# A change to a kernel

A Trainium2 kernel in raw Bass. Each change is traced through the code before it is run; then its result is given, and at the end why.

## The inputs

From the reference program:

~~~python
kernel_name = 'mk_xattn_ffn_d1_seqx_r8_90b915'
~~~

The reference program's inputs, by name, type and shape:

~~~text
x: float32 [2, 512, 128]
ctx_1024: float32 [2, 77, 128]
L0_xattn_Wq: float32 [128, 128]
L0_xattn_bq: float32 [128]
L0_xattn_Wk: float32 [128, 128]
L0_xattn_bk: float32 [128]
L0_xattn_Wv: float32 [128, 128]
L0_xattn_bv: float32 [128]
L0_xattn_Wo: float32 [128, 128]
L0_xattn_bo: float32 [128]
L0_ffn_switch_w: float32 [128, 8]
L0_ffn_switch_b: float32 [8]
L0_ffn_w1: float32 [8, 128, 512]
L0_ffn_b1: float32 [8, 512]
L0_ffn_w2: float32 [8, 512, 128]
L0_ffn_b2: float32 [8, 128]
~~~

## The kernel

This version passes the check below.

~~~python
from contextlib import ExitStack
import numpy as np
import concourse.bass as bass
from concourse import mybir
P = 128
B, S, D = 2, 512, 128
SK = 77
H, DH = 16, 8
E, F = 8, 512
NTOK = B * S
C = NTOK // P
CB = S // P
G = 4
GD = D // G
HG = H // G
KT = 3
KR = -(-HG * SK // KT)
KC = KT * KR
FC = F // P
NX = C - 1
NT = E + NX
W1, W2 = 0, F
WB = 2 * F
WCOLS = 2 * F + FC
MEAN, RSTD, PROB, TOK = D, D + 1, D + 2, D + 3
ROW = D + 4
EPS = 1e-5
AHEAD = 2
LEAD = 3
KW, KB, QB, IDENT = 0, D, D + G, D + G + 1
KMASK = IDENT + P
KSIGN = KMASK + HG
CTX = KSIGN + 1
NFIRST = CTX + B * SK
QW, VW, OW, RW = 0, D, 2 * D, 3 * D
NSECOND = 3 * D + E
VMASK = 0
DESC = VMASK + KT * P
TRI = DESC + E
JUMP = TRI + E * E
BASE = JUMP + E
TILE_NO = BASE + E
NCONST = TILE_NO + NX
TILES_PER = (1 - 2.0 ** -12) / P
ROUND = 1.5 * 2.0 ** 23
def first_constants():
    p = np.arange(P)
    t = np.zeros((P, P + HG + 1), np.float32)
    t[:, 0:P] = np.eye(P)
    for h in range(HG):
        t[:, P + h] = (p % GD) // DH == h
    t[:, P + HG] = -((p // GD) % 2)
    return t
def constants():
    t = np.zeros((P, NCONST), np.float32)
    p = np.arange(P)
    for k in range(KT):
        for r in range(KR):
            key = k * KR + r
            if key < HG * SK:
                t[r, VMASK + k * P:VMASK + (k + 1) * P] = (p % GD) // DH == key // SK
    e = np.arange(E)
    t[:, DESC:DESC + E] = E - e
    t[:, TRI:TRI + E * E] = P * (e[None, :] < e[:, None]).reshape(-1)
    t[:, JUMP:JUMP + E] = (E - 1) * P - P * e
    t[:, BASE:BASE + E] = P * e
    t[:, TILE_NO:TILE_NO + NX] = P * np.arange(NX)
    return t
def build_program(nc, x, w_first, w_second, rows_1, const, weights, b2, out):
    F32, F32R, BF16, I32 = mybir.dt.float32, mybir.dt.float32r, mybir.dt.bfloat16, mybir.dt.int32
    ALU, ACT, AX = mybir.AluOpType, mybir.ActivationFunctionType, mybir.AxisListType.X
    ctx = ExitStack()
    with ctx:
        def sb(name, shape, dt=F32):
            return ctx.enter_context(nc.sbuf_tensor(name, shape, dt))
        def sem(name):
            return ctx.enter_context(nc.semaphore(name))
        x_sb = sb("x_sb", [P, C, D])
        w1st = sb("w1st", [P, NFIRST])
        w2nd = sb("w2nd", [P, NSECOND])
        cst = sb("cst", [P, NCONST])
        brow = sb("brow", [P, 2 * D + E])
        wkrep = sb("wkrep", [P, G, 4, GD])
        ctxrep = sb("ctxrep", [P, B, KC])
        bvm = sb("bvm", [KR, KT, P])
        sel = sb("sel", [P, 2, G, 4, GD], F32R)
        tri_bf = sb("tri_bf", [P, 2 * P], BF16)
        heat = sb("heat", [P, 512], BF16)
        mean_w = sb("mean_w", [P, P])
        rw_c = sb("rw_c", [P, E])
        half = sb("half", [P, C])
        warm = sb("warm", [P, 2])
        stats = sb("stats", [P, C, 6])
        ln1 = sb("ln1", [P, C, 2])
        var_eps = sb("var_eps", [P, C])
        rstd1 = sb("rstd1", [P, C])
        xn = sb("xn", [P, C, D])
        xnT = sb("xnT", [P, B, S])
        q_part = sb("q_part", [P, B, 2, S], F32R)
        q_stack = sb("q_stack", [P, B, G, S], F32R)
        kf = sb("kf", [P, G, B * SK])
        kpart = sb("kpart", [P, G, B * SK], F32R)
        kblk = sb("kblk", [P, B, G, KC], F32R)
        vtmp = sb("vtmp", [KR, B, KT * P])
        vblk = sb("vblk", [KR, B, KT, P])
        attT = sb("attT", [P, B, S])
        rows = sb("rows", [P, C, ROW])
        logit = sb("logit", [P, C, E])
        lmax = sb("lmax", [P, C])
        lsub = sb("lsub", [P, C, E])
        sig = sb("sig", [P, 2, C, E])
        lexp = sb("lexp", [P, C, E])
        lsum = sb("lsum", [P, C])
        eq = sb("eq", [P, C, E])
        first = sb("first", [P, C])
        chosen = sb("chosen", [P, C, E], BF16)
        rounded = sb("rounded", [P, B, E])
        extra = sb("extra", [P, B, E])
        before = sb("before", [P, E, E])
        opened = sb("opened", [P, B, E])
        total = sb("total", [P, 1])
        jump = sb("jump", [P, B, E])
        thresh1 = sb("thresh1", [P, E])
        round1 = sb("round1", [P, E])
        adjust = sb("adjust", [P, E])
        slot8 = sb("slot8", [P, C, E])
        late = sb("late", [P, CB, E])
        slot = sb("slot", [P, C], I32)
        upto = sb("upto", [1, B, E])
        cmp_t = sb("cmp_t", [1, B, NX, E])
        owner_f = sb("owner_f", [1, B, NX])
        owner_s = sb("owner_s", [1, NX])
        owner = sb("owner", [1, NX], I32)
        blank = sb("blank", [P, ROW])
        shared = sb("shared", [P, B * KT * G * S])
        probs = shared[0:KR, :].rearrange("p (b t g s) -> p b t g s", b=B, t=KT, g=G)
        srow, sxn, sxnT, y_sb, o_sb = (
            shared[:, NT * at:NT * (at + n)].rearrange("p (i n) -> p i n", i=NT)
            for at, n in ((0, ROW), (ROW, D), (ROW + D, P), (ROW + D + P, D), (ROW + 2 * D + P, D)))
        hT = shared[:, NT * (ROW + 3 * D + P):NT * (ROW + 3 * D + P) + 3 * F].rearrange("p (i n) -> p i n", i=3)
        w_sb = sb("w_sb", [P, NT, WCOLS])
        b2_sb = sb("b2_sb", [P, NT, D])
        pair = [ctx.enter_context(nc.psum_tensor(f"pair{i}", [P, 2, 512], F32)) for i in range(2)]
        bank = [ctx.enter_context(nc.psum_tensor(f"bank{i}", [P, 512], F32)) for i in range(4)]
        k_ps, v_ps = pair
        xT_ps = [bank[0], bank[1]]
        q_ps = bank[2]
        stack_ps = [bank[0], bank[3]]
        att_ps = [bank[1], bank[2]]
        y_ps = [[bank[0][:, c * D:(c + 1) * D] for c in range(CB)],
                [t[:, 0:D] for t in (bank[3], bank[1], pair[0][:, 0, :], pair[0][:, 1, :])]]
        x1T_ps = [[bank[3][:, c * P:(c + 1) * P] for c in range(CB)],
                  [t[:, 0:P] for t in (pair[1][:, 0, :], pair[1][:, 1, :], bank[3], bank[1])]]
        logit_ps = [bank[1], bank[2]]
        rank_bank = [bank[0], pair[0][:, 0, :]]
        rank_ps = [t[:, 0:CB * E].rearrange("p (c e) -> p c e", c=CB) for t in rank_bank]
        count_ps = [t[:, CB * E:CB * E + E] for t in rank_bank]
        mean_ps = pair[1][:, 1, KT * P:KT * P + E]
        h_ps = [pair[1][:, 0, :], pair[1][:, 1, :]]
        t_ps = [bank[0], bank[1]]
        f_ps = [bank[2], bank[3]]
        slots_dram = nc.dram_tensor("slots_dram", (NT * P, ROW), F32).ap()
        x_in = [sem(f"x_in{b}") for b in range(B)]
        first_in, second_in, cst_in, brow_in = sem("first_in"), sem("second_in"), sem("cst_in"), sem("brow_in")
        w_in, wx_in, b2_in = sem("w_in"), sem("wx_in"), sem("b2_in")
        blank_ok, blanked, stored = sem("blank_ok"), sem("blanked"), sem("stored")
        sent = [sem("sent"), sem("sent_last")]
        srow_in = [sem(f"srow_in{i}") for i in range(3)]
        pool_step, dve_step = sem("pool_step"), sem("dve_step")
        half_ok, heat_ok, ones_ok, sel_zero, tok_ok = (sem("half_ok"), sem("heat_ok"), sem("ones_ok"), sem("sel_zero"),
                                                       sem("tok_ok"))
        wkrep_ok, ctxrep_ok, bvm_ok, tri_ok, sel_ok = (sem("wkrep_ok"), sem("ctxrep_ok"), sem("bvm_ok"),
                                                       sem("tri_ok"), sem("sel_ok"))
        rw_ok = sem("rw_ok")
        aggr_ok, rstd_ok, xn_ok, xT_ok, xT_copied = (sem("aggr_ok"), sem("rstd_ok"), sem("xn_ok"),
                                                     sem("xT_ok"), sem("xT_copied"))
        xb_ok = sem("xb_ok")
        k_ok, kpart_ok, kblk_ok, v_ok, v_read, vblk_ok = (sem("k_ok"), sem("kpart_ok"), sem("kblk_ok"),
                                                          sem("v_ok"), sem("v_read"), sem("vblk_ok"))
        q_ok, qhi_ok, qlo_ok, stack_ok = sem("q_ok"), sem("qhi_ok"), sem("qlo_ok"), sem("stack_ok")
        stacked = [sem(f"stacked{i}") for i in range(2)]
        score_ok, prob_ok, att_ok, att_copied = sem("score_ok"), sem("prob_ok"), sem("att_ok"), sem("att_copied")
        y_ok, x1_ok, aggr2_ok, rstd2_ok = sem("y_ok"), sem("x1_ok"), sem("aggr2_ok"), sem("rstd2_ok")
        x1T_ok, x1T_copied, logit_ok, logit_read = sem("x1T_ok"), sem("x1T_copied"), sem("logit_ok"), sem("logit_read")
        lsub_ok, sig_ok, chosen_ok, rank_ok, rank_read = (sem("lsub_ok"), sem("sig_ok"), sem("chosen_ok"),
                                                          sem("rank_ok"), sem("rank_read"))
        slot_ok, owner_ok, prob_row_ok = sem("slot_ok"), sem("owner_ok"), sem("prob_row_ok")
        sxn_ok, sT_ok, sT_copied, h_ok, gelu_ok, f_ok, f_read, o_ok = (
            sem("sxn_ok"), sem("sT_ok"), sem("sT_copied"), sem("h_ok"), sem("gelu_ok"), sem("f_ok"),
            sem("f_read"), sem("o_ok"))
        units = [(0, t, pr) for pr in range(2) for t in range(KT)] + [(1, t, pr) for t in range(KT) for pr in range(2)]
        ATT_AFTER = {(b, t): 1 + max(n for n, u in enumerate(units) if u[:2] == (b, t)) for b in range(B) for t in range(KT)}
        ACT_STACKS = (0, 2)
        srow_parts = [(0, 2), (2, 5), (5, NT)]
        block = ctx.enter_context(nc.Block())
        @block.sync
        def _(sp):
            xv = x.rearrange("(c p) d -> p c d", p=P)
            sp.dma_start(x_sb[:, 0:CB, :], xv[:, 0:CB, :]).then_inc(x_in[0], 16)
            sp.dma_start(w2nd[:], w_second).then_inc(second_in, 16)
            sp.dma_start(x_sb[:, CB:C, :], xv[:, CB:C, :]).then_inc(x_in[1], 16)
            sp.dma_start(cst[:], const).then_inc(cst_in, 16)
            sp.dma_start(brow[:], rows_1.to_broadcast([P, 2 * D + E])).then_inc(brow_in, 16)
            sp.wait_ge(blank_ok, 2)
            sp.dma_start(slots_dram.rearrange("(n p) r -> p n r", p=P), blank[:].unsqueeze(1).to_broadcast([P, NT, ROW])
                         ).then_inc(blanked, 16)
            for e in range(0, E, 2):
                sp.dma_start(w_sb[:, e:e + 2, :], weights[e:e + 2].rearrange("e p n -> p e n")).then_inc(w_in, 16)
            sp.dma_start(b2_sb[:, 0:E, :], b2.rearrange("e d -> (e d)").unsqueeze(0).to_broadcast([P, E * D])
                         .rearrange("p (e d) -> p e d", e=E)).then_inc(b2_in, 16)
            sp.wait_ge(sent[0], 16 * (CB + 1))
            sp.wait_ge(sent[1], 16 * (CB - 1))
            for i, (a, z) in enumerate(srow_parts):
                sp.dma_start(srow[:, a:z, :], slots_dram[a * P:z * P, :].rearrange("(n p) r -> p n r", p=P)
                             ).then_inc(srow_in[i], 16)
            sp.wait_ge(owner_ok, 1)
            for i in range(NX):
                e = sp.value_load(owner[0:1, i:i + 1], min_val=0, max_val=E - 1)
                sp.dma_start(w_sb[:, E + i, :], weights[bass.ds(e, 1)].rearrange("e p n -> p (e n)")).then_inc(wx_in, 16)
                sp.dma_start(b2_sb[:, E + i, :], b2[bass.ds(e, 1)].to_broadcast([P, D])).then_inc(wx_in, 16)
        @block.gpsimd
        def _(pool):
            gp = nc.gpsimd
            gp.memset(heat[:], -0.5).then_inc(heat_ok, 1)
            gp.memset(half[:], -0.5).then_inc(half_ok, 1)
            gp.memset(ctxrep[:, :, HG * SK:KC], 0.0).then_inc(ctxrep_ok, 1)
            gp.memset(sel[:].bitcast(F32), 0.0).then_inc(sel_zero, 1)
            gp.memset(blank[:], 0.0).then_inc(blank_ok, 1)
            pool.wait_ge(blank_ok, 1)
            gp.memset(blank[:, TOK:TOK + 1].bitcast(I32), NTOK).then_inc(blank_ok, 1)
            gp.iota(rows[:, :, TOK:TOK + 1].bitcast(I32).rearrange("p c o -> p (c o)"), pattern=[[P, C]], base=0,
                    channel_multiplier=1).then_inc(tok_ok, 1)
            gp.memset(mean_w[:], 1.0 / D).then_inc(ones_ok, 1)
            gp.memset(kblk[:, :, :, HG * SK:KC].bitcast(F32), 0.0).then_inc(kblk_ok, 1)
            gp.memset(tri_bf[:], 1.0).then_inc(tri_ok, 1)
            for b in range(B):
                cs = slice(b * CB, (b + 1) * CB)
                pool.wait_ge(aggr_ok, b + 1)
                gp.tensor_scalar(var_eps[:, cs], ln1[:, cs, 1], EPS, None, ALU.add).then_inc(pool_step, 1)
                pool.wait_ge(pool_step, b + 1)
                if b == 0:
                    pool.wait_ge(half_ok, 1)
                gp.tensor_tensor(rstd1[:, cs], var_eps[:, cs], half[:, cs], ALU.pow).then_inc(rstd_ok, 1)
            pool.wait_ge(tri_ok, 1)
            gp.affine_select(out=tri_bf[:, 0:P], in_=tri_bf[:, 0:P], compare_op=ALU.is_gt, fill=0.0, base=0,
                             pattern=[[1, P]], channel_multiplier=-1).then_inc(tri_ok, 1)
            pool.wait_ge(brow_in, 16)
            pool.wait_ge(cst_in, 16)
            gp.tensor_tensor(bvm[:], cst[0:KR, VMASK:VMASK + KT * P].rearrange("p (t n) -> p t n", t=KT),
                             brow[0:KR, 0:D].unsqueeze(1).to_broadcast([KR, KT, P]), ALU.mult).then_inc(bvm_ok, 1)
            for b in range(B):
                cs = slice(b * CB, (b + 1) * CB)
                pool.wait_ge(xn_ok, (b + 1) * CB)
                gp.tensor_tensor(x_sb[:, cs, :], x_sb[:, cs, :], brow[:, D:2 * D].unsqueeze(1).to_broadcast([P, CB, D]),
                                 ALU.add).then_inc(xb_ok, 1)
            for n in range(C // 2):
                cs = slice(2 * n, 2 * n + 2)
                pool.wait_ge(aggr2_ok, n + 1)
                gp.tensor_scalar(var_eps[:, cs], rows[:, cs, RSTD], EPS, None, ALU.add).then_inc(pool_step, 1)
                pool.wait_ge(pool_step, B + n + 1)
                gp.tensor_tensor(rows[:, cs, RSTD], var_eps[:, cs], half[:, cs], ALU.pow).then_inc(rstd2_ok, 1)
            pool.wait_ge(blanked, 16)
            pool.wait_ge(tok_ok, 1)
            for b in range(B):
                pool.wait_ge(rstd2_ok, (b + 1) * CB // 2)
                pool.wait_ge(prob_row_ok, b + 1)
                pool.wait_ge(slot_ok, b + 1)
                for c in range(b * CB, (b + 1) * CB):
                    gp.indirect_dma_start(slots_dram, bass.IndirectOffsetOnAxis(ap=slot[:, c:c + 1], axis=0),
                                          rows[:, c, :], None, bounds_check=NT * P - 1, oob_is_err=False
                                          ).then_inc(sent[c > CB], 16)
            for i in range(NT):
                pool.wait_ge(o_ok, i + 1)
                gp.indirect_dma_start(out, bass.IndirectOffsetOnAxis(ap=srow[:, i, TOK:TOK + 1].bitcast(I32), axis=0),
                                      o_sb[:, i, :], None, bounds_check=NTOK - 1, oob_is_err=False).then_inc(stored, 16)
            pool.wait_ge(stored, 16 * NT)
        @block.vector
        def _(dve):
            v = nc.vector
            steps = [0]
            def note(ins):
                steps[0] += 1
                ins.then_inc(dve_step, 1)
                return steps[0]
            def need(step):
                dve.wait_ge(dve_step, step)
            def done(ins):
                need(note(ins))
            def normalise_first(b):
                dve.wait_ge(rstd_ok, b + 1)
                for c in range(b * CB, (b + 1) * CB):
                    v.tensor_scalar(xn[:, c, :], x_sb[:, c, :], ln1[:, c, 0:1], rstd1[:, c:c + 1],
                                    ALU.subtract, ALU.mult).then_inc(xn_ok, 1)
            def moments(b):
                dve.wait_ge(x_in[b], 16)
                for c in range(b * CB, (b + 1) * CB):
                    ins = v.bn_stats(stats[:, c, :], x_sb[:, c, :])
                done(ins)
                for c in range(b * CB, (b + 1) * CB):
                    ins = v.bn_aggr(ln1[:, c, :], stats[:, c, :])
                ins.then_inc(aggr_ok, 1)
            def split_low(b):
                dve.wait_ge(qhi_ok, b + 1)
                v.scalar_tensor_tensor(q_part[:, b, 1, :], q_ps[:], w1st[:, QB:QB + 1], q_part[:, b, 0, :].bitcast(F32),
                                       ALU.add, ALU.subtract).then_inc(qlo_ok, 1)
            def copy_stack(n):
                dve.wait_ge(stack_ok, n + 1)
                v.tensor_copy(q_stack[:, n // G, n % G, :], stack_ps[n % 2][:]).then_inc(stacked[n % 2], 1)
            moments(0)
            dve.wait_ge(first_in, 16)
            dve.wait_ge(sel_zero, 1)
            idg = w1st[:, IDENT:IDENT + P].rearrange("p (g d) -> p g d", g=G).unsqueeze(2).to_broadcast([P, G, 2, GD])
            v.tensor_copy(sel[:, 0, :, 0:2, :], idg).then_inc(sel_ok, 1)
            v.tensor_copy(sel[:, 1, :, 2:4, :], idg).then_inc(sel_ok, 1)
            moments(1)
            normalise_first(0)
            dve.wait_ge(k_ok, 1)
            done(v.tensor_tensor(kf[:].rearrange("p (a g) k -> p a g k", a=2),
                                 k_ps[:, :, 0:2 * B * SK].rearrange("p a (g k) -> p a g k", g=2),
                                 w1st[:, KB:KB + G].rearrange("p (a g) -> p a g", a=2).unsqueeze(3)
                                 .to_broadcast([P, 2, 2, B * SK]), ALU.add))
            done(v.tensor_copy(kpart[:], kf[:]))
            flat = "p g k -> p (g k)"
            v.scalar_tensor_tensor(kpart[:].rearrange(flat), kpart[:].bitcast(F32).rearrange(flat),
                                   w1st[:, KSIGN:KSIGN + 1], kf[:].rearrange(flat),
                                   ALU.mult, ALU.add).then_inc(kpart_ok, 1)
            kb = kpart[:].rearrange("p g (b k) -> p b g k", b=B).bitcast(F32)
            def mask_keys(b):
                dve.wait_ge(kpart_ok, 1)
                for h in range(HG):
                    v.tensor_scalar(kblk[:, b, :, h * SK:(h + 1) * SK], kb[:, b], w1st[:, KMASK + h:KMASK + h + 1], None,
                                    ALU.mult).then_inc(kblk_ok, 1)
            mask_keys(0)
            split_low(0)
            dve.wait_ge(v_ok, 1)
            dve.wait_ge(cst_in, 16)
            for b in range(B):
                v.tensor_tensor(vtmp[:, b, :], v_ps[0:KR, b, 0:KT * P], cst[0:KR, VMASK:VMASK + KT * P], ALU.mult
                                ).then_inc(v_read, 1)
            copy_stack(1)
            v.tensor_tensor(rw_c[:], w2nd[:, RW:RW + E], mean_ps, ALU.subtract).then_inc(rw_ok, 1)
            normalise_first(1)
            def add_value_bias(b):
                dve.wait_ge(v_read, B)
                dve.wait_ge(bvm_ok, 1)
                v.tensor_tensor(vblk[:, b].rearrange("p t n -> p (t n)"), vtmp[:, b, :],
                                bvm[:].rearrange("p t n -> p (t n)"), ALU.add).then_inc(vblk_ok, 1)
            add_value_bias(0)
            dve.wait_ge(xT_ok, B)
            v.tensor_copy(xnT[:, 1, :], xT_ps[1][:]).then_inc(xT_copied, 1)
            copy_stack(3)
            mask_keys(1)
            add_value_bias(1)
            split_low(1)
            copy_stack(4)
            for n in range(G + 1, 2 * G):
                copy_stack(n)
            def add_residual(n):
                dve.wait_ge(y_ok, CB)
                dve.wait_ge(xb_ok, 1)
                v.tensor_tensor(rows[:, n, 0:D], y_ps[0][n], x_sb[:, n, :], ALU.add).then_inc(x1_ok, 1)
            def x1_stats(n):
                dve.wait_ge(x1_ok, n + 1)
                return v.bn_stats(stats[:, n, :], rows[:, n, 0:D])
            def x1_moments(n):
                for m in (n, n + 1):
                    ins = v.bn_aggr(rows[:, m, MEAN:RSTD + 1], stats[:, m, :])
                ins.then_inc(aggr2_ok, 1)
            bc = [P, CB, E]
            rows_of = [slice(b * CB, (b + 1) * CB) for b in range(B)]
            def choose(b):
                cs = rows_of[b]
                dve.wait_ge(logit_ok, CB * (b + 1))
                dve.wait_ge(rstd2_ok, (b + 1) * CB // 2)
                v.tensor_tensor(logit[:, cs, :], logit_ps[b][:, 0:CB * E].rearrange("p (c e) -> p c e", c=CB),
                                rows[:, cs, RSTD:RSTD + 1].to_broadcast(bc), ALU.mult).then_inc(logit_read, 1)
                dve.wait_ge(logit_read, b + 1)
                done(v.tensor_tensor(logit[:, cs, :], logit[:, cs, :],
                                     brow[:, 2 * D:2 * D + E].unsqueeze(1).to_broadcast(bc), ALU.add))
                done(v.tensor_reduce(lmax[:, cs], logit[:, cs, :], AX, ALU.max))
                big = lmax[:, cs].unsqueeze(2).to_broadcast(bc)
                is_big = note(v.tensor_tensor(eq[:, cs, :], logit[:, cs, :], big, ALU.is_equal))
                v.tensor_tensor(lsub[:, cs, :], logit[:, cs, :], big, ALU.subtract).then_inc(lsub_ok, 1)
                need(is_big)
                done(v.tensor_tensor(eq[:, cs, :], eq[:, cs, :], cst[:, DESC:DESC + E].unsqueeze(1).to_broadcast(bc), ALU.mult))
                done(v.tensor_reduce(first[:, cs], eq[:, cs, :], AX, ALU.max))
                v.tensor_tensor(chosen[:, cs, :], eq[:, cs, :], first[:, cs].unsqueeze(2).to_broadcast(bc),
                                ALU.is_equal).then_inc(chosen_ok, 1)
            def prob_reciprocal(b):
                dve.wait_ge(sig_ok, 2 * (b + 1))
                return note(v.reciprocal(lexp[:, rows_of[b], :], sig[:, 1, rows_of[b], :]))
            def prob_exp(b):
                cs = rows_of[b]
                return note(v.tensor_tensor(lexp[:, cs, :], lexp[:, cs, :], sig[:, 0, cs, :], ALU.mult))
            def prob_sum(b):
                return note(v.tensor_reduce(lsum[:, rows_of[b]], lexp[:, rows_of[b], :], AX, ALU.add))
            def prob_store(b):
                v.reciprocal(rows[:, rows_of[b], PROB], lsum[:, rows_of[b]]).then_inc(prob_row_ok, 1)
            def tiles_before(b):
                return note(v.scalar_tensor_tensor(
                    before[:], rounded[:, b, :].unsqueeze(1).to_broadcast([P, E, E]), ROUND,
                    cst[:, TRI:TRI + E * E].rearrange("p (e f) -> p e f", e=E), ALU.subtract, ALU.mult))
            def sum_before(b):
                return note(v.tensor_reduce(opened[:, b, :], before[:], AX, ALU.add))
            def in_slots(b):
                return note(v.tensor_scalar(extra[:, b, :], rounded[:, b, :], ROUND, float(P), ALU.subtract, ALU.mult))
            def store_slots(b, s8):
                with nc.allow_low_precision(reason="slot numbers are whole and small"):
                    v.tensor_reduce(slot[:, rows_of[b]], s8, AX, ALU.add).then_inc(slot_ok, 1)
            base4 = cst[:, BASE:BASE + E].unsqueeze(1).to_broadcast(bc)
            add_residual(0)
            add_residual(1)
            x1_stats(0)
            pair_ok = note(x1_stats(1))
            add_residual(2)
            add_residual(3)
            need(pair_ok)
            x1_moments(0)
            x1_stats(2)
            done(x1_stats(3))
            x1_moments(2)
            for c in range(CB):
                dve.wait_ge(x1T_ok, CB)
                v.tensor_copy(xnT[:, 0, c * P:(c + 1) * P], x1T_ps[0][c]).then_inc(x1T_copied, 1)
            choose(0)
            s8 = slot8[:, rows_of[0], :]
            step = prob_reciprocal(0)
            x1_stats(CB)
            need(step)
            step = prob_exp(0)
            pair_ok = note(x1_stats(CB + 1))
            need(step)
            step = prob_sum(0)
            x1_stats(CB + 2)
            need(pair_ok)
            x1_moments(CB)
            pair_ok = note(x1_stats(CB + 3))
            need(step)
            prob_store(0)
            need(pair_ok)
            x1_moments(CB + 2)
            dve.wait_ge(rank_ok, 1)
            done(v.tensor_scalar(rounded[:, 0, :], count_ps[0], TILES_PER, ROUND, ALU.mult, ALU.add))
            step = tiles_before(0)
            based = note(v.tensor_tensor(s8, rank_ps[0], base4, ALU.add))
            need(step)
            step = sum_before(0)
            v.scalar_tensor_tensor(late[:], rank_ps[0], P - 0.5, chosen[:, rows_of[0], :], ALU.is_gt, ALU.mult
                                   ).then_inc(rank_read, 1)
            need(step)
            step = note(v.tensor_tensor(jump[:, 0, :], opened[:, 0, :], cst[:, JUMP:JUMP + E], ALU.add))
            s_ok = note(v.tensor_tensor(s8, s8, chosen[:, rows_of[0], :], ALU.mult))
            dve.wait_ge(rank_read, 1)
            need(step)
            step = note(v.tensor_tensor(late[:], late[:], jump[:, 0, :].unsqueeze(1).to_broadcast(bc), ALU.mult))
            extra_ok = in_slots(0)
            need(step)
            step = note(v.tensor_tensor(s8, s8, late[:], ALU.add))
            need(extra_ok)
            v.tensor_scalar(thresh1[:], extra[:, 0, :], P - 0.5, None, ALU.add)
            need(step)
            store_slots(0, s8)
            note(v.tensor_tensor(total[:], opened[:, 0, E - 1:E], extra[:, 0, E - 1:E], ALU.add))
            note(v.tensor_tensor(adjust[:], opened[:, 0, :], extra[:, 0, :], ALU.add))
            step = note(v.tensor_scalar(round1[:], extra[:, 0, :], -1.0 / P, ROUND, ALU.mult, ALU.add))
            need(step)
            v.tensor_copy(upto[:, 0, :], adjust[0:1, :])
            step = note(v.tensor_scalar(opened[:, 0, :], adjust[:], total[:], -1.0, ALU.subtract, ALU.mult))
            choose(1)
            cs = rows_of[1]
            s8 = slot8[:, cs, :]
            need(prob_reciprocal(1))
            exp_ok = prob_exp(1)
            dve.wait_ge(rank_ok, 2)
            step = note(v.scalar_tensor_tensor(rounded[:, 1, :], count_ps[1], TILES_PER, round1[:], ALU.mult, ALU.add))
            is_late = note(v.tensor_tensor(late[:], rank_ps[1], thresh1[:].unsqueeze(1).to_broadcast(bc), ALU.is_gt))
            need(step)
            step = tiles_before(1)
            s_ok = note(v.scalar_tensor_tensor(s8, rank_ps[1], P - 0.5, jump[:, 0, :].unsqueeze(1).to_broadcast(bc),
                                               ALU.is_gt, ALU.mult))
            need(step)
            step = sum_before(1)
            need(s_ok)
            s_ok = note(v.tensor_tensor(s8, s8, rank_ps[1], ALU.add))
            need(step)
            step = note(v.tensor_tensor(jump[:, 1, :], opened[:, 1, :], opened[:, 0, :], ALU.add))
            is_late = note(v.tensor_tensor(late[:], late[:], chosen[:, cs, :], ALU.mult))
            need(s_ok)
            s_ok = note(v.tensor_tensor(s8, s8, base4, ALU.add))
            need(is_late)
            step = note(v.tensor_tensor(late[:], late[:], jump[:, 1, :].unsqueeze(1).to_broadcast(bc), ALU.mult))
            need(s_ok)
            s_ok = note(v.tensor_tensor(s8, s8, chosen[:, cs, :], ALU.mult))
            sum_ok = prob_sum(1)
            need(s_ok)
            step = note(v.tensor_tensor(s8, s8, late[:], ALU.add))
            need(sum_ok)
            prob_store(1)
            need(step)
            store_slots(1, s8)
            need(in_slots(1))
            done(v.tensor_tensor(upto[:, 1, :], opened[0:1, 1, :], extra[0:1, 1, :], ALU.add))
            done(v.tensor_scalar(upto[:, 1, :], upto[:, 1, :], total[0:1, :], None, ALU.add))
            done(v.tensor_tensor(cmp_t[:], upto[:].unsqueeze(2).to_broadcast([1, B, NX, E]),
                                 cst[0:1, TILE_NO:TILE_NO + NX].unsqueeze(1).unsqueeze(3).to_broadcast([1, B, NX, E]), ALU.is_le))
            done(v.tensor_reduce(owner_f[:], cmp_t[:], AX, ALU.add))
            done(v.scalar_tensor_tensor(owner_s[:], owner_f[:, 0, :], E - 0.5, owner_f[:, 0, :], ALU.is_lt, ALU.mult))
            done(v.tensor_tensor(owner_s[:], owner_s[:], owner_f[:, 1, :], ALU.add))
            v.tensor_scalar(owner[:], owner_s[:], float(E - 1), None, ALU.min).then_inc(owner_ok, 1)
            def normalise(i):
                for n, (a, z) in enumerate(srow_parts):
                    if i == a:
                        dve.wait_ge(srow_in[n], 16)
                v.tensor_scalar(sxn[:, i, :], srow[:, i, 0:D], srow[:, i, MEAN:MEAN + 1], srow[:, i, RSTD:RSTD + 1],
                                ALU.subtract, ALU.mult).then_inc(sxn_ok, 1)
            def copy_T(i):
                dve.wait_ge(sT_ok, i + 1)
                v.tensor_copy(sxnT[:, i, :], t_ps[i % 2][:, 0:P]).then_inc(sT_copied, 1)
            def finish(i):
                dve.wait_ge(f_ok, i + 1)
                if i == 0:
                    dve.wait_ge(b2_in, 16)
                if i == E:
                    dve.wait_ge(wx_in, 32 * NX)
                v.tensor_tensor(y_sb[:, i, :], f_ps[i % 2][:, 0:D], b2_sb[:, i, :], ALU.add).then_inc(f_read, 1)
                dve.wait_ge(f_read, i + 1)
                v.scalar_tensor_tensor(o_sb[:, i, :], y_sb[:, i, :], srow[:, i, PROB:PROB + 1], srow[:, i, 0:D],
                                       ALU.mult, ALU.add).then_inc(o_ok, 1)
            for i in range(LEAD):
                normalise(i)
            for i in range(AHEAD):
                copy_T(i)
                normalise(i + LEAD)
            for i in range(NT):
                if i + AHEAD < NT:
                    copy_T(i + AHEAD)
                if i + AHEAD + LEAD < NT:
                    normalise(i + AHEAD + LEAD)
                finish(i)
        @block.scalar
        def _(act):
            a = nc.scalar
            act.dma_start(w1st[:], w_first).then_inc(first_in, 16)
            act.wait_ge(half_ok, 1)
            a.activation(warm[:, 0:1], half[:, 0:1], ACT.Sigmoid)
            act.wait_ge(first_in, 16)
            a.copy(wkrep[:], w1st[:, KW:KW + D].rearrange("p (g d) -> p g d", g=G).unsqueeze(2).to_broadcast([P, G, 4, GD])
                   ).then_inc(wkrep_ok, 1)
            for b in range(B):
                a.copy(ctxrep[:, b, 0:HG * SK].rearrange("p (h k) -> p h k", h=HG),
                       w1st[:, CTX + b * SK:CTX + (b + 1) * SK].unsqueeze(1).to_broadcast([P, HG, SK])).then_inc(ctxrep_ok, 1)
            def split_high(b):
                act.wait_ge(q_ok, b + 1)
                a.activation(q_part[:, b, 0, :], q_ps[:], ACT.Identity, bias=w1st[:, QB:QB + 1]).then_inc(qhi_ok, 1)
            def copy_stack(n):
                act.wait_ge(stack_ok, n + 1)
                a.copy(q_stack[:, n // G, n % G, :], stack_ps[n % 2][:]).then_inc(stacked[n % 2], 1)
            def sigmoid(n):
                b, t, pr = units[n]
                act.wait_ge(score_ok, n + 1)
                a.activation(probs[:, b, t, 2 * pr:2 * pr + 2, :], pair[n % 2][0:KR, :, :], ACT.Sigmoid,
                             scale=float(DH) ** -0.5).then_inc(prob_ok, 1)
            def copy_attention(b):
                act.wait_ge(att_ok, b + 1)
                for c in range(CB):
                    a.copy(attT[:, b, c * P:(c + 1) * P], att_ps[b][:, c * P:(c + 1) * P]).then_inc(att_copied, 1)
            def copy_x1T(b):
                for c in range(CB):
                    act.wait_ge(x1T_ok, b * CB + c + 1)
                    a.copy(xnT[:, b, c * P:(c + 1) * P], x1T_ps[b][c]).then_inc(x1T_copied, 1)
            def router_sigmoids(b):
                cs = slice(b * CB, (b + 1) * CB)
                act.wait_ge(lsub_ok, b + 1)
                for k, sign in enumerate((1.0, -1.0)):
                    a.activation(sig[:, k, cs, :], lsub[:, cs, :], ACT.Sigmoid, scale=sign).then_inc(sig_ok, 1)
            act.wait_ge(xT_ok, 1)
            a.copy(xnT[:, 0, :], xT_ps[0][:]).then_inc(xT_copied, 1)
            split_high(0)
            copy_stack(ACT_STACKS[0])
            for n in range(len(units)):
                sigmoid(n)
                if n == 0:
                    copy_stack(ACT_STACKS[1])
                if n == 2:
                    split_high(1)
                if n == 8:
                    copy_attention(0)
            copy_attention(1)
            router_sigmoids(0)
            for n in range(CB, C):
                act.wait_ge(y_ok, n + 1)
                a.copy(rows[:, n, 0:D], y_ps[1][n - CB]).then_inc(x1_ok, 1)
            copy_x1T(1)
            router_sigmoids(1)
            a.activation(warm[:, 1:2], half[:, 0:1], ACT.Gelu_apprx_tanh)
            for i in range(NT):
                act.wait_ge(h_ok, i + 1)
                if i >= 3:
                    act.wait_ge(f_ok, i - 2)
                if i == E:
                    act.wait_ge(wx_in, 32 * NX)
                for k in range(FC):
                    a.activation(hT[:, i % 3, k * P:(k + 1) * P], h_ps[i % 2][:, k * P:(k + 1) * P], ACT.Gelu_apprx_tanh,
                                 bias=w_sb[:, i, WB + k:WB + k + 1]).then_inc(gelu_ok, 1)
        @block.tensor
        def _(pe):
            mm, tr = nc.tensor.matmul, nc.tensor.transpose
            ident = w1st[:, IDENT:IDENT + P]
            ones_bf = tri_bf[:, P:2 * P]
            def all_stacked(last):
                for par in range(2):
                    if (n := (last + 2 - par) // 2) > 0:
                        pe.wait_ge(stacked[par], n)
            def transpose_x(b):
                for c in range(CB):
                    pe.wait_ge(xn_ok, b * CB + c + 1)
                    ins = tr(xT_ps[b][:, c * P:(c + 1) * P], xn[:, b * CB + c, :], ident)
                ins.then_inc(xT_ok, 1)
            def project_q(b):
                pe.wait_ge(xT_copied, b + 1)
                pe.wait_ge(second_in, 16)
                if b:
                    pe.wait_ge(qlo_ok, b)
                mm(q_ps[:], w2nd[:, QW:QW + D], xnT[:, b, :], start=True, stop=True).then_inc(q_ok, 1)
            def stack_q(n):
                b, g = n // G, n % G
                if g == 0:
                    pe.wait_ge(qlo_ok, b + 1)
                if n == 0:
                    pe.wait_ge(sel_ok, 2)
                if n >= 2:
                    pe.wait_ge(stacked[n % 2], n // 2)
                for k in range(2):
                    ins = mm(stack_ps[n % 2][:], sel[:, k, g].rearrange("p r d -> p (r d)"), q_part[:, b, k, :],
                             start=(k == 0), stop=(k == 1))
                ins.then_inc(stack_ok, 1)
            def score(n):
                b, t, pr = units[n]
                if n == 0:
                    pe.wait_ge(kblk_ok, 1 + HG)
                if b and units[n - 1][0] == 0:
                    pe.wait_ge(kblk_ok, 1 + HG * B)
                if n == 1:
                    pe.wait_ge(v_read, B)
                    pe.wait_ge(rw_ok, 1)
                if n >= 2:
                    pe.wait_ge(prob_ok, n - 1)
                for j in range(2):
                    g = 2 * pr + j
                    all_stacked(b * G + g)
                    ins = mm(pair[n % 2][0:KR, j, :], kblk[:, b, g, t * KR:(t + 1) * KR], q_stack[:, b, g, :],
                             start=True, stop=True)
                ins.then_inc(score_ok, 1)
            def attend(b, t):
                pe.wait_ge(prob_ok, ATT_AFTER[b, t])
                if t == 0:
                    pe.wait_ge(vblk_ok, B)
                    pe.wait_ge([xT_copied, qlo_ok][b], B)
                for g in range(G):
                    ins = mm(att_ps[b][g * GD:(g + 1) * GD, :], vblk[:, b, t, g * GD:(g + 1) * GD],
                             probs[:, b, t, g, :], start=(t == 0), stop=(t == KT - 1))
                if t == KT - 1:
                    ins.then_inc(att_ok, 1)
            def project_out(b, cs):
                for c in cs:
                    if b == 0:
                        all_stacked(2 * G - 1)
                    pe.wait_ge(att_copied, b * CB + c + 1)
                    mm(y_ps[b][c], attT[:, b, c * P:(c + 1) * P], w2nd[:, OW:OW + D], start=(b == 0), stop=True
                       ).then_inc(y_ok, 1)
            def start_residual(cs):
                for c in cs:
                    (x1T_held, logit_held, score_held, score_held)[c]()
                    pe.wait_ge(xb_ok, B)
                    mm(y_ps[1][c], ident, x_sb[:, CB + c, :], start=True, stop=False)
            def x1T_held():
                pe.wait_ge(x1T_copied, CB)
            def logit_held():
                pe.wait_ge(logit_read, 1)
            def score_held():
                pe.wait_ge(prob_ok, len(units))
            def transpose_x1(b, cs):
                for c in cs:
                    n = b * CB + c
                    if b:
                        score_held()
                        if c >= 2:
                            pe.wait_ge(x1_ok, CB + c - 1)
                    else:
                        all_stacked(2 * G - 1)
                    pe.wait_ge(x1_ok, n + 1)
                    tr(x1T_ps[b][c], rows[:, n, 0:D], ident).then_inc(x1T_ok, 1)
            def router(b, cs):
                for c in cs:
                    n = b * CB + c
                    if c == 0:
                        pe.wait_ge(rw_ok, 1)
                        if b == 0:
                            pe.wait_ge(att_copied, CB)
                        else:
                            pe.wait_ge(att_copied, 2 * CB)
                    pe.wait_ge(x1T_copied, n + 1)
                    mm(logit_ps[b][:, c * E:(c + 1) * E], xnT[:, b, c * P:(c + 1) * P], rw_c[:], start=True, stop=True
                       ).then_inc(logit_ok, 1)
            def rank(b):
                pe.wait_ge(chosen_ok, b + 1)
                pe.wait_ge(tri_ok, 2)
                pe.wait_ge(heat_ok, 1)
                pe.wait_ge(x1_ok, CB * (b + 1))
                ch = chosen[:].rearrange("p c e -> p (c e)")
                at, w = b * CB * E, CB * E
                acc = rank_bank[b]
                mm(acc[:, 0:w], tri_bf[:, 0:P], ch[:, at:at + w], start=True, stop=False, skip_group_check=True)
                for s in range(1, CB):
                    mm(acc[:, s * E:w], ones_bf, ch[:, at:at + w - s * E], start=False, stop=False, skip_group_check=True)
                if b:
                    for c in range(CB):
                        mm(rank_ps[b], ones_bf, chosen[:, c, :].unsqueeze(1).to_broadcast([P, CB, E]), start=False,
                           stop=False, skip_group_check=True)
                mm(count_ps[b], ones_bf, heat[:, 0:E], start=False, stop=False, skip_group_check=True)
                for c in range((b + 1) * CB):
                    ins = mm(count_ps[b], ones_bf, chosen[:, c, :], start=False, stop=(c == (b + 1) * CB - 1),
                             skip_group_check=True)
                ins.then_inc(rank_ok, 1)
            def keep_warm(bank_free, n):
                for _ in range(n):
                    mm(bank_free, heat[:, 0:P], heat[:], start=True, stop=True)
            every = range(CB)
            pe.wait_ge(heat_ok, 1)
            keep_warm(q_ps[:], 9)
            pe.wait_ge(first_in, 16)
            pe.wait_ge(wkrep_ok, 1)
            for g in range(G):
                ins = mm(k_ps[:, g // 2, (g % 2) * B * SK:(g % 2 + 1) * B * SK], wkrep[:, g].rearrange("p r d -> p (r d)"),
                         w1st[:, CTX:CTX + B * SK], start=True, stop=True)
            ins.then_inc(k_ok, 1)
            def project_v(b):
                for t in range(KT):
                    ins = mm(v_ps[0:KR, b, t * P:(t + 1) * P], ctxrep[:, b, t * KR:(t + 1) * KR], w2nd[:, VW:VW + D],
                             start=True, stop=True)
                return ins
            pe.wait_ge(ctxrep_ok, B + 1)
            pe.wait_ge(second_in, 16)
            project_v(0)
            transpose_x(0)
            project_v(1)
            pe.wait_ge(ones_ok, 1)
            mm(mean_ps, mean_w[:], w2nd[:, RW:RW + E], start=True, stop=True).then_inc(v_ok, 1)
            project_q(0)
            keep_warm(bank[1][:], 7)
            stack_q(0)
            stack_q(1)
            score(0)
            score(1)
            transpose_x(1)
            stack_q(2)
            stack_q(3)
            score(2)
            project_q(1)
            score(3)
            score(4)
            score(5)
            stack_q(4)
            stack_q(5)
            attend(0, 0)
            score(6)
            stack_q(6)
            stack_q(7)
            attend(0, 1)
            score(7)
            score(8)
            attend(0, 2)
            score(9)
            score(10)
            project_out(0, every)
            attend(1, 0)
            score(11)
            transpose_x1(0, every)
            attend(1, 1)
            router(0, every)
            attend(1, 2)
            start_residual(every)
            project_out(1, every)
            rank(0)
            for step in range(CB + 1):
                if step < CB:
                    transpose_x1(1, [step])
                if step:
                    router(1, [step - 1])
            rank(1)
            def transpose_slots(i):
                pe.wait_ge(sxn_ok, i + 1)
                if i >= 2:
                    pe.wait_ge(sT_copied, i - 1)
                tr(t_ps[i % 2][:, 0:P], sxn[:, i, :], ident).then_inc(sT_ok, 1)
            def up(i):
                pe.wait_ge(sT_copied, i + 1)
                if i == 0:
                    pe.wait_ge(w_in, 16 * E // 2)
                if i == E:
                    pe.wait_ge(wx_in, 32 * NX)
                if i >= 2:
                    pe.wait_ge(gelu_ok, FC * (i - 1))
                for k in range(FC):
                    ins = mm(h_ps[i % 2][:, k * P:(k + 1) * P], w_sb[:, i, W1 + k * P:W1 + (k + 1) * P], sxnT[:, i, :],
                             start=True, stop=True)
                ins.then_inc(h_ok, 1)
            def down(i):
                if i >= 2:
                    pe.wait_ge(f_read, i - 1)
                for k in range(FC):
                    pe.wait_ge(gelu_ok, FC * i + k + 1)
                    ins = mm(f_ps[i % 2][:, 0:D], hT[:, i % 3, k * P:(k + 1) * P], w_sb[:, i, W2 + k * D:W2 + (k + 1) * D],
                             start=(k == 0), stop=(k == FC - 1))
                ins.then_inc(f_ok, 1)
            pe.wait_ge(sent[0], 16 * (CB + 1))
            pe.wait_ge(rank_read, 1)
            keep_warm(bank[0][:], 15)
            transpose_slots(0)
            keep_warm(bank[3][:], 1)
            for i in range(1, AHEAD):
                transpose_slots(i)
            for i in range(NT):
                up(i)
                if i + AHEAD < NT:
                    transpose_slots(i + AHEAD)
                if i >= 1:
                    down(i - 1)
            down(NT - 1)
def kernel(x, ctx_1024, L0_xattn_Wq, L0_xattn_bq, L0_xattn_Wk, L0_xattn_bk, L0_xattn_Wv, L0_xattn_bv, L0_xattn_Wo,
           L0_xattn_bo, L0_ffn_switch_w, L0_ffn_switch_b, L0_ffn_w1, L0_ffn_b1, L0_ffn_w2, L0_ffn_b2):
    import concourse.bacc as bacc
    from concourse.bass_utils import run_bass_kernel_spmd
    a = np.asarray
    cat = np.concatenate
    w1, w2, b1 = a(L0_ffn_w1), a(L0_ffn_w2), a(L0_ffn_b1)
    arrays = {
        "tokens": a(x).reshape(NTOK, D),
        "w_first": cat([a(L0_xattn_Wk).T, np.tile(a(L0_xattn_bk).reshape(G, 1, GD), (1, 4, 1)).reshape(G, P).T,
                        a(L0_xattn_bq).reshape(D, 1), first_constants(), a(ctx_1024).reshape(B * SK, D).T], axis=1),
        "w_second": cat([a(L0_xattn_Wq).T, a(L0_xattn_Wv).T, a(L0_xattn_Wo).T, a(L0_ffn_switch_w)], axis=1),
        "bias_row": cat([a(L0_xattn_bv), a(L0_xattn_bo), a(L0_ffn_switch_b)]).reshape(1, 2 * D + E),
        "const": constants(),
        "weights": cat([w1, w2.reshape(E, FC, P, D).transpose(0, 2, 1, 3).reshape(E, P, F),
                        b1.reshape(E, FC, P).transpose(0, 2, 1)], axis=2),
        "b2": a(L0_ffn_b2),
    }
    arrays = {k: np.ascontiguousarray(v) for k, v in arrays.items()}
    nc = bacc.Bacc("TRN2", target_bir_lowering=False, num_devices=1)
    aps = [nc.dram_tensor(k, v.shape, mybir.dt.from_np(v.dtype), kind="ExternalInput").ap() for k, v in arrays.items()]
    out = nc.dram_tensor("result", (NTOK, D), mybir.dt.float32, kind="ExternalOutput").ap()
    build_program(nc, *aps, out)
    r = run_bass_kernel_spmd(nc, [arrays], core_ids=[0])
    return r.results[0]["result"].reshape(B, S, D)
~~~

## The check

Each version is built for the chip and then run in the instruction-level simulator with its race detector on. The run must end, and the outputs must be finite and agree with the reference within bounds. A version can fail by a data race, a semaphore race, a deadlock, NaN or inf, wrong values, a read of memory that it has not written, or a refusal by the build. The simulator fills memory that was never written with NaN and refuses most reads of bytes that still belong to an earlier tile.

## Change 1, to the kernel above

~~~diff
--- before.py
+++ after.py
@@ -148,11 +148,11 @@
         stack_ps = [bank[0], bank[3]]
         att_ps = [bank[1], bank[2]]
         y_ps = [[bank[0][:, c * D:(c + 1) * D] for c in range(CB)],
-                [t[:, 0:D] for t in (bank[3], bank[1], pair[0][:, 0, :], pair[0][:, 1, :])]]
+                [t[:, 0:D] for t in (bank[3], bank[0], pair[0][:, 0, :], pair[0][:, 1, :])]]
         x1T_ps = [[bank[3][:, c * P:(c + 1) * P] for c in range(CB)],
-                  [t[:, 0:P] for t in (pair[1][:, 0, :], pair[1][:, 1, :], bank[3], bank[1])]]
+                  [t[:, 0:P] for t in (pair[1][:, 0, :], pair[1][:, 1, :], bank[3], bank[0])]]
         logit_ps = [bank[1], bank[2]]
-        rank_bank = [bank[0], pair[0][:, 0, :]]
+        rank_bank = [bank[1], pair[0][:, 0, :]]
         rank_ps = [t[:, 0:CB * E].rearrange("p (c e) -> p c e", c=CB) for t in rank_bank]
         count_ps = [t[:, CB * E:CB * E + E] for t in rank_bank]
         mean_ps = pair[1][:, 1, KT * P:KT * P + E]
@@ -368,7 +368,7 @@
                 ins.then_inc(aggr2_ok, 1)
             bc = [P, CB, E]
             rows_of = [slice(b * CB, (b + 1) * CB) for b in range(B)]
-            def choose(b):
+            def largest_logit(b):
                 cs = rows_of[b]
                 dve.wait_ge(logit_ok, CB * (b + 1))
                 dve.wait_ge(rstd2_ok, (b + 1) * CB // 2)
@@ -382,8 +382,14 @@
                 is_big = note(v.tensor_tensor(eq[:, cs, :], logit[:, cs, :], big, ALU.is_equal))
                 v.tensor_tensor(lsub[:, cs, :], logit[:, cs, :], big, ALU.subtract).then_inc(lsub_ok, 1)
                 need(is_big)
-                done(v.tensor_tensor(eq[:, cs, :], eq[:, cs, :], cst[:, DESC:DESC + E].unsqueeze(1).to_broadcast(bc), ALU.mult))
-                done(v.tensor_reduce(first[:, cs], eq[:, cs, :], AX, ALU.max))
+            def weigh(b):
+                cs = rows_of[b]
+                return note(v.tensor_tensor(eq[:, cs, :], eq[:, cs, :],
+                                            cst[:, DESC:DESC + E].unsqueeze(1).to_broadcast(bc), ALU.mult))
+            def heaviest(b):
+                return note(v.tensor_reduce(first[:, rows_of[b]], eq[:, rows_of[b], :], AX, ALU.max))
+            def choose(b):
+                cs = rows_of[b]
                 v.tensor_tensor(chosen[:, cs, :], eq[:, cs, :], first[:, cs].unsqueeze(2).to_broadcast(bc),
                                 ALU.is_equal).then_inc(chosen_ok, 1)
             def prob_reciprocal(b):
@@ -422,27 +428,33 @@
             for c in range(CB):
                 dve.wait_ge(x1T_ok, CB)
                 v.tensor_copy(xnT[:, 0, c * P:(c + 1) * P], x1T_ps[0][c]).then_inc(x1T_copied, 1)
+            s8 = slot8[:, rows_of[0], :]
+            largest_logit(0)
+            step = weigh(0)
+            x1_stats(CB)
+            need(step)
+            step = heaviest(0)
+            pair_ok = note(x1_stats(CB + 1))
+            need(step)
             choose(0)
-            s8 = slot8[:, rows_of[0], :]
-            step = prob_reciprocal(0)
-            x1_stats(CB)
-            need(step)
-            step = prob_exp(0)
-            pair_ok = note(x1_stats(CB + 1))
-            need(step)
-            step = prob_sum(0)
-            x1_stats(CB + 2)
             need(pair_ok)
             x1_moments(CB)
+            x1_stats(CB + 2)
             pair_ok = note(x1_stats(CB + 3))
-            need(step)
-            prob_store(0)
+            step = prob_reciprocal(0)
             need(pair_ok)
             x1_moments(CB + 2)
+            need(step)
+            exp_ok = prob_exp(0)
             dve.wait_ge(rank_ok, 1)
-            done(v.tensor_scalar(rounded[:, 0, :], count_ps[0], TILES_PER, ROUND, ALU.mult, ALU.add))
+            step = note(v.tensor_scalar(rounded[:, 0, :], count_ps[0], TILES_PER, ROUND, ALU.mult, ALU.add))
+            need(exp_ok)
+            sum_ok = prob_sum(0)
+            need(step)
             step = tiles_before(0)
-            based = note(v.tensor_tensor(s8, rank_ps[0], base4, ALU.add))
+            v.tensor_tensor(s8, rank_ps[0], base4, ALU.add)
+            need(sum_ok)
+            prob_store(0)
             need(step)
             step = sum_before(0)
             v.scalar_tensor_tensor(late[:], rank_ps[0], P - 0.5, chosen[:, rows_of[0], :], ALU.is_gt, ALU.mult
@@ -466,6 +478,9 @@
             need(step)
             v.tensor_copy(upto[:, 0, :], adjust[0:1, :])
             step = note(v.tensor_scalar(opened[:, 0, :], adjust[:], total[:], -1.0, ALU.subtract, ALU.mult))
+            largest_logit(1)
+            need(weigh(1))
+            need(heaviest(1))
             choose(1)
             cs = rows_of[1]
             s8 = slot8[:, cs, :]
@@ -670,13 +685,13 @@
                        ).then_inc(y_ok, 1)
             def start_residual(cs):
                 for c in cs:
-                    (x1T_held, logit_held, score_held, score_held)[c]()
+                    (x1T_held, y_held, score_held, score_held)[c]()
                     pe.wait_ge(xb_ok, B)
                     mm(y_ps[1][c], ident, x_sb[:, CB + c, :], start=True, stop=False)
             def x1T_held():
                 pe.wait_ge(x1T_copied, CB)
-            def logit_held():
-                pe.wait_ge(logit_read, 1)
+            def y_held():
+                pe.wait_ge(x1_ok, CB)
             def score_held():
                 pe.wait_ge(prob_ok, len(units))
             def transpose_x1(b, cs):
@@ -706,7 +721,10 @@
                 pe.wait_ge(chosen_ok, b + 1)
                 pe.wait_ge(tri_ok, 2)
                 pe.wait_ge(heat_ok, 1)
-                pe.wait_ge(x1_ok, CB * (b + 1))
+                if b:
+                    pe.wait_ge(x1_ok, C)
+                else:
+                    pe.wait_ge(logit_read, 1)
                 ch = chosen[:].rearrange("p c e -> p (c e)")
                 at, w = b * CB * E, CB * E
                 acc = rank_bank[b]
@@ -777,8 +795,8 @@
             score(11)
             transpose_x1(0, every)
             attend(1, 1)
+            attend(1, 2)
             router(0, every)
-            attend(1, 2)
             start_residual(every)
             project_out(1, every)
             rank(0)
@@ -792,6 +810,8 @@
                 pe.wait_ge(sxn_ok, i + 1)
                 if i >= 2:
                     pe.wait_ge(sT_copied, i - 1)
+                if i == 1:
+                    pe.wait_ge(rank_read, 1)
                 tr(t_ps[i % 2][:, 0:P], sxn[:, i, :], ident).then_inc(sT_ok, 1)
             def up(i):
                 pe.wait_ge(sT_copied, i + 1)
@@ -814,7 +834,6 @@
                              start=(k == 0), stop=(k == FC - 1))
                 ins.then_inc(f_ok, 1)
             pe.wait_ge(sent[0], 16 * (CB + 1))
-            pe.wait_ge(rank_read, 1)
             keep_warm(bank[0][:], 15)
             transpose_slots(0)
             keep_warm(bank[3][:], 1)
~~~

### Trace

1. The hunks in order.
 - `y_ps[1][1]` and `x1T_ps[1][3]` move from bank 1 to bank 0. `rank_bank[0]` moves from bank 0 to bank 1, and `rank_ps[0]` and `count_ps[0]` go with it.
 - `choose` is cut into `largest_logit`, `weigh`, `heaviest` and `choose`, which touch `eq`, `first`, `chosen` and `dve_step`.
 - The DVE order for batch 0 changes. The x1 statistics interleave with the choice, the probability steps come later, and `based` loses its increment.
 - Batch 1 calls the four pieces in turn.
 - `start_residual(c=1)` waits on `x1_ok` through `y_held`, no longer on `logit_read`.
 - `rank(0)` waits on `logit_read`, `rank(1)` on `x1_ok`.
 - `attend(1, 2)` comes before `router(0, every)`.
 - The `rank_read` wait moves from before the bank 0 warm-up to `transpose_slots(1)`.

2. Bank 0: who still reads it when `mm(y_ps[1][1], ident, ..., start=True, stop=False)` writes?
 - Its last content is `y_ps[0]`, four 128-column slices, read by DVE `add_residual(0..3)`, each with `x1_ok` +1.
 - `y_held` waits `x1_ok >= 4`.
 - Could ACT supply part of that 4? ACT's first `x1_ok` follows `y_ok >= 5`, and PE raises `y_ok` to 5 only in `project_out(1)`, after `start_residual`. The four are DVE's alone.
 - The earlier stack reads of bank 0 are covered by `all_stacked(2 * G - 1)` in `project_out(0)`.

3. Does the open accumulation in bank 0 keep its bits? By the Trainium skill's PSUM page a `first_mm` matmul clears the written bits of the whole bank on the quadrants it writes.
 - Between the residual matmul and `project_out(1)` c=1 (`start=False`), PE writes pair0[0] and pair0[1], then bank 3 for c=0. None is in bank 0.
 - `rank(0)`, with its `start=True`, is now in bank 1 and comes after `project_out(1)`. The sum stays intact.

4. Transpose c=3 of batch 1 writes bank 0, where `y_ps[1][1]` (row n=5) lived.
 - Its waits are `x1_ok >= CB + c - 1 = 6` and then `x1_ok >= 8`.
 - ACT's copy of n=5 is the increment to 6.
 - For c=2, bank 3 held n=4, and the wait is 5. The indices still match because both lists moved their bank 1 entry to bank 0 together. Transposes c=0 and c=1 use pair1 after `score_held`.

5. Bank 1 under `rank(0)`.
 - Earlier contents are `att_ps[0]`, read by ACT, then logits in columns 0:32. `router(0)` waits `att_copied >= 4` before overwriting attention.
 - `rank(0)` waits `chosen_ok >= 1` and `logit_read >= 1`. The latter sits on the only DVE read of `logit_ps[0]`. Its second increment needs `logit_ok >= 8`, later on PE, so the 1 is unambiguous.
 - Is the dropped `x1_ok >= 4` still needed? It guarded the residual reads of bank 0, which rank no longer writes. For b=1, `x1_ok >= C` (8) covers ACT's read of `y_ps[1][2]` in pair0[0].
 - The first rank matmul clears bank 1's bits. Columns 32:40 then take the `heat` matmul as an overwrite, and the rest accumulate.

6. Can two engines meet in bank 1 afterwards?
 - DVE reads `count_ps[0]` and `rank_ps[0]` after `rank_ok >= 1`. Meanwhile PE runs `transpose_x1(1)` (pair1, bank 3, bank 0), `router(1)` (bank 2) and `rank(1)` (pair0[0]). None is bank 1.
 - The next bank 1 write is `transpose_slots(1)`, with `rank_read >= 1` just before it.
 - The unsignalled `v.tensor_tensor(s8, rank_ps[0], base4, ALU.add)` also reads bank 1. It precedes the `late` instruction that carries `rank_read` on DVE, and `need(step)` for `sum_before` follows it as well. PE has further waited `sent[0] >= 80`, whose fifth send depends on `slot_ok >= 2`, far past those reads.

7. Is the bank 0 warm-up safe without `rank_read`?
 - Its latest reader is ACT's copy of `x1T_ps[1][3]`, the eighth `x1T_copied`. PE itself waits for 8 in `router(1, [3])`, before `rank(1)` and before `keep_warm(bank[0][:], 15)`. It closes without any rank wait.

8. Deadlock trial: `x1_stats(CB)` now stands before `choose(0)` and waits `x1_ok >= 5`.
 - That needs ACT past `router_sigmoids(0)`. `lsub_ok` is raised inside `largest_logit(0)`, already issued.
 - It also needs `y_ok >= 5`, from `project_out(1)`. PE gets there through `start_residual`: `x1T_copied >= 4` (DVE, earlier), `x1_ok >= 4` (DVE, earlier), `prob_ok >= 12` and `xb_ok >= 2`. None needs `chosen_ok`.
 - `project_out(1)` needs `att_copied >= 5..8`, from `copy_attention(1)`, after `att_ok >= 2` in `attend(1, 2)`, issued before.
 - `x1_stats(CB + 1)` needs 6, by the same path. Then `choose(0)` raises `chosen_ok`, for which PE first waits in `rank(0)`. No cycle forms.
 - Statistics 7 and 8 also come from ACT before `copy_x1T(1)`. Pool's four `aggr2_ok` waits come before its scatters and do not depend on `prob_row_ok`.

9. `attend(1, 2)` before `router(0)`: attention 1 is in bank 2, the logits in bank 1. It waits `prob_ok >= 12`; `score(11)` was issued earlier, so ACT reaches it. `att_copied` may pass 4 before `router(0)` looks, but one engine makes all its increments, and attention 0's come first.

10. DVE hazards in the choice. The Trainium skill's VectorE page warns that the drain does not make a same-engine read-after-write safe, so each pair needs a wait.
 - `eq`: `need(is_big)` precedes `weigh(0)`. `need(step)` for `weigh` precedes `heaviest(0)`, and `need(step)` for that precedes `choose(0)`.
 - `stats[4]` and `stats[5]`: `need(pair_ok)` is on the later of the two, with strict FIFO on this engine, then `x1_moments(CB)`. `stats[6]` and `stats[7]`: the second `pair_ok` precedes `x1_moments(CB + 2)`.
 - `chosen`, read by `late`: the second `pair_ok` step is issued after `choose(0)` and waited for.
 - Batch 1 wraps `weigh(1)` and `heaviest(1)` in `need`.

11. DVE hazards in the probabilities and slots.
 - `prob_reciprocal(0)` waits `sig_ok >= 2`, which covers both sigmoids. `need(step)` precedes `prob_exp(0)`, `need(exp_ok)` precedes `prob_sum(0)`, and `need(sum_ok)` precedes `prob_store(0)`.
 - `rounded`: with the exponential at count k, it is k+1, the sum k+2. `need(step)` waits k+1 before `tiles_before(0)`, which is k+3.
 - `s8`: the add has no count. `sum_before(0)` takes k+4 after it, and `need(step)` waits k+4 before `s8 * chosen`. Does k+4 imply that the add is finished? The engine's queue is strict FIFO, and the add is followed by `prob_store`, `sum_before` and `late` before its consumer, so more than one DVE instruction intervenes. The suspicion closes there.

12. Names: `based` and `logit_held` have no remaining user. `y_held` is defined before `start_residual` is called. `s8` is assigned before its first use. The moved operands are PSUM slices of PE, ACT and DVE with fp32 data, within one bank.

13. Weighing: no fault was found. The riskiest new accesses are the bank 0 residual write, closed by `pe.wait_ge(x1_ok, CB)`, and the uncounted `s8` add, closed by the wait on the later `sum_before`. The new DVE wait on `x1_ok` before the choice has a complete supply chain. The forecast is a pass.

Verdict before the run: it passes the check (chance of passing: 90 in 100).

### Result

The version passed the check.

## Why change 1 passed

A near version failed with a data race:

~~~text
RaceCondition: Single-core race (core 0)
READ(stats) without proper synchronization with prior op WRITE(stats) which is DVE instruction #76, but this READ is only synchronized with DVE instructions through #75.
Prior Instruction I-475 : DVE BNStats wait:S[x1_ok]>=6 out=[dt.float32@stats_set+30:[[48, 128], [1, 6]]] in=[dt.float32@rows_set+660:[[1056, 128], [1, 128]]] 
Current Instruction I-481 : DVE BNStatsAggregate out=[dt.float32@rows_set+788:[[1056, 128], [1, 2]]] in=[dt.float32@stats_set+30:[[48, 128], [1, 6]]]  update:S[aggr2_ok]++1
~~~

From that version to this one (the hunks that bear on the fault; one other is left out):

~~~diff
--- before.py
+++ after.py
@@ -369,5 +369,5 @@
             bc = [P, CB, E]
             rows_of = [slice(b * CB, (b + 1) * CB) for b in range(B)]
-            def choose(b, between=(lambda: None,) * 2):
+            def largest_logit(b):
                 cs = rows_of[b]
                 dve.wait_ge(logit_ok, CB * (b + 1))
@@ -383,11 +383,12 @@
                 v.tensor_tensor(lsub[:, cs, :], logit[:, cs, :], big, ALU.subtract).then_inc(lsub_ok, 1)
                 need(is_big)
-                step = note(v.tensor_tensor(eq[:, cs, :], eq[:, cs, :], cst[:, DESC:DESC + E].unsqueeze(1).to_broadcast(bc),
-                                            ALU.mult))
-                between[0]()
-                need(step)
-                step = note(v.tensor_reduce(first[:, cs], eq[:, cs, :], AX, ALU.max))
-                between[1]()
-                need(step)
+            def weigh(b):
+                cs = rows_of[b]
+                return note(v.tensor_tensor(eq[:, cs, :], eq[:, cs, :],
+                                            cst[:, DESC:DESC + E].unsqueeze(1).to_broadcast(bc), ALU.mult))
+            def heaviest(b):
+                return note(v.tensor_reduce(first[:, rows_of[b]], eq[:, rows_of[b], :], AX, ALU.max))
+            def choose(b):
+                cs = rows_of[b]
                 v.tensor_tensor(chosen[:, cs, :], eq[:, cs, :], first[:, cs].unsqueeze(2).to_broadcast(bc),
                                 ALU.is_equal).then_inc(chosen_ok, 1)
@@ -428,21 +429,31 @@
                 dve.wait_ge(x1T_ok, CB)
                 v.tensor_copy(xnT[:, 0, c * P:(c + 1) * P], x1T_ps[0][c]).then_inc(x1T_copied, 1)
-            choose(0, [lambda: x1_stats(CB), lambda: x1_stats(CB + 1)])
             s8 = slot8[:, rows_of[0], :]
-            pair_ok = note(x1_stats(CB + 2))
+            largest_logit(0)
+            step = weigh(0)
+            x1_stats(CB)
+            need(step)
+            step = heaviest(0)
+            pair_ok = note(x1_stats(CB + 1))
+            need(step)
+            choose(0)
+            need(pair_ok)
             x1_moments(CB)
+            x1_stats(CB + 2)
+            pair_ok = note(x1_stats(CB + 3))
             step = prob_reciprocal(0)
-            pair_ok = note(x1_stats(CB + 3))
-            need(step)
-            step = prob_exp(0)
+            need(pair_ok)
             x1_moments(CB + 2)
             need(step)
-            step = prob_sum(0)
-            need(step)
+            exp_ok = prob_exp(0)
+            dve.wait_ge(rank_ok, 1)
+            step = note(v.tensor_scalar(rounded[:, 0, :], count_ps[0], TILES_PER, ROUND, ALU.mult, ALU.add))
+            need(exp_ok)
+            sum_ok = prob_sum(0)
+            need(step)
+            step = tiles_before(0)
+            v.tensor_tensor(s8, rank_ps[0], base4, ALU.add)
+            need(sum_ok)
             prob_store(0)
-            dve.wait_ge(rank_ok, 1)
-            done(v.tensor_scalar(rounded[:, 0, :], count_ps[0], TILES_PER, ROUND, ALU.mult, ALU.add))
-            step = tiles_before(0)
-            based = note(v.tensor_tensor(s8, rank_ps[0], base4, ALU.add))
             need(step)
             step = sum_before(0)
~~~

The easiest place to break was the new interleaving of x1 statistics with the batch 0 choice. `x1_moments(CB)` reads `stats` of chunks 4 and 5, so it must wait for both writers. This version keeps that with `pair_ok = note(x1_stats(CB + 1))` and `need(pair_ok)` ahead of `x1_moments(CB)`. Chunk 4 was written earlier on the same queue, so the same wait covers it.

The near version issued `x1_stats(CB + 1)` through `between[1]()` without `note`, after the counted `heaviest`-type reduce. Its `need(step)` therefore reached only that reduce. The later `pair_ok` counted `x1_stats(CB + 2)` and was not waited for before `x1_moments(CB)`. The message fits: I-475 writes `stats_set+30` (5 × 6, chunk 5) as #76, and I-481 reads it with synchronisation only "through #75".

The deciding rule is that a DVE read of an earlier DVE write needs a wait reaching that write or an explicit drain between the two. The message enforces it. The Trainium skill's VectorE page also says the drain does not make this safe, though it reports that one intervening DVE op removed the stale read. Three DVE ops stand between the pair in the near version, so harm on a chip is unclear and not run.

The trace in hindsight. Step 10 decided it: it places `need(pair_ok)` on the later of the `stats[4]` and `stats[5]` writers, before `x1_moments(CB)`, exactly what the near version lacked. Step 11 is thinly argued: it closes the uncounted `s8` add partly on intervening instructions, where the sufficient ground is `need(step)` on the later counted `sum_before(0)`. The pass settles for the checker the uncounted `s8` add, the wait on `x1_ok` ahead of `choose(0)`, and the moved `rank_read` wait. Step 13 ranked other accesses as riskiest and left the `stats` pair out. No step rested on left-out lines.

To carry over. When DVE statistics are interleaved into another chain, check for each aggregate that some wait reaches the last write it reads; a wait on a step issued before that write does not cover it.
